# A change to a kernel

A Trainium2 kernel in raw Bass. Each change is traced through the code before it is run; then its result is given, and at the end why.

## The inputs

The reference program's inputs, by name, type and shape:

~~~text
L0_attn_hidden_states: float32 [16, 512, 256]
L0_attn_W_in: float32 [256, 1024]
L0_attn_conv_w: float32 [4, 512]
L0_attn_conv_b: float32 [512]
L0_attn_W_x: float32 [512, 48]
L0_attn_W_dt: float32 [16, 512]
L0_attn_b_dt: float32 [512]
L0_attn_A_log: float32 [512, 16]
L0_attn_D: float32 [512]
L0_attn_W_out: float32 [512, 256]
L0_ffn_w_gate: float32 [704, 256]
L0_ffn_w_up: float32 [704, 256]
L0_ffn_w_down: float32 [256, 704]
L1_attn_Wq: float32 [256, 256]
L1_attn_bq: float32 [256]
L1_attn_Wk: float32 [256, 256]
L1_attn_bk: float32 [256]
L1_attn_Wv: float32 [256, 256]
L1_attn_bv: float32 [256]
L1_attn_Wo: float32 [256, 256]
L1_attn_bo: float32 [256]
L1_ffn_base_w: float32 [256, 256]
L1_ffn_base_b: float32 [256]
L1_ffn_lora_A: float32 [256, 8]
L1_ffn_lora_B: float32 [8, 8, 256]
L1_ffn_router_w: float32 [8, 256]
L1_ffn_router_b: float32 [8]
~~~

## The kernel

This version passes the check below. Parts that the changes do not touch are left out, as marked.

~~~python
from contextlib import ExitStack
import numpy as np
import concourse.bass as bass
from concourse import mybir
F32 = mybir.dt.float32
BF16 = mybir.dt.bfloat16
I16 = mybir.dt.uint16
ALU = mybir.AluOpType
ACT = mybir.ActivationFunctionType
AX = mybir.AxisListType
P = 128
B, L, D = 16, 512, 256
T = L // P
KD = D // P
I = 704
IK = -(-I // P)
IL = I - (IK - 1) * P
QB = 16
DI = 512
C = DI // P
NS = 16
RK = 16
CONV = 4
H, HD = 16, 16
G = 4
J = H // G
E, R = 8, 8
EPS = 1e-5
MAGIC = 1.5 * 2.0 ** 22
BINADE = 2.0 ** 22 - 4.0
NUDGE = 1.0 + 2.0 ** -22
MASKED = -1e30
Q = 4
E8 = P // NS
ROUNDS = C * Q
PARTS = 2
WIDE = Q // PARTS
NU, ND, NX = 3, 2, 4
PIECES = ((0, 240), (240, 240), (480, 224))
PAIRS = ((0, 0), (0, 1), (0, 2), (1, 0), (1, 1), (2, 0))
POS = HD * len(PAIRS)
MAXROW = POS + 6
SROWS = MAXROW + 3
NPT = 8
SHARED = 2048 + NPT * 512 + 1024
FRONT = 1024 + 5 * I + IK * P
class Steps:
    def __init__(self, sem, names):
        self.sem, self.names, self.at = sem, names, 0
        self.index = {n: k + 1 for k, n in enumerate(names)}
        assert len(self.index) == len(names)
    def step(self, name):
        assert self.names[self.at] == name, (self.names[self.at], name)
        self.at = (self.at + 1) % len(self.names)
        return 1
    def after(self, run, name):
        return run * len(self.names) + self.index[name]
def after(start, steps):
    for t in steps:
        yield start + t
def weave(*threads):
    due = [next(t, None) for t in threads]
    while any(d is not None for d in due):
        k = min((d, k) for k, d in enumerate(due) if d is not None)[1]
        due[k] = next(threads[k], None)
def build(nc, a, out):
    with ExitStack() as ctx:
        def sb(name, shape, dt=F32):
            return ctx.enter_context(nc.sbuf_tensor(name, shape, dt))
        def pb(name):
            return ctx.enter_context(nc.psum_tensor(name, [P, 512], F32))
        def sem(name):
            return ctx.enter_context(nc.semaphore(name))
# ... lines 74 to 107 left out
        LAG = 2
        WORK = [(w, n) for step in range(B + LAG) for w, n in (("back", step - LAG), ("front", step), ("head", step)) if 0 <= n < B]
        FFNS = [e for e in WORK if e[0] != "head"]
        heads_before = lambda r: sum(w == "head" for w, _ in WORK[:WORK.index(FFNS[r])])
        class Norm:
            def __init__(self, tag, memory):
                self.stats = sb(f"stats_{tag}", [P, T, 6])
                self.mv = sb(f"mv_{tag}", [P, T, 2])
                self.var = sb(f"var_{tag}", [P, T])
                self.rstd = sb(f"rstd_{tag}", [P, T])
                self.hat = memory[:, 0:T * D].rearrange("p (t d) -> p t d", t=T)
                self.hat_t = memory[:, T * D:T * D + KD * L].rearrange("p (k l) -> p k l", k=KD)
                self.less, self.bias = sb(f"less_{tag}", [P, T]), sb(f"bias_{tag}", [P, T])
                self.dve = Steps(sem(f"norm_dve_{tag}"), [f"{s}{t}" for s in ("stats", "mv") for t in range(T)])
                self.pool = Steps(sem(f"norm_pool_{tag}"), ["less", "var", "rstd", "bias"])
                self.act = Steps(sem(f"norm_act_{tag}"), [f"hat{t}" for t in range(T)])
        nm, nr = Norm("m", sb("hats_m", [P, T * D + KD * L])), Norm("r", sb("hats_r", [P, T * D + KD * L]))
        QS = ["max", "scale", "nudged", "inverse", "scaled", "up", "down"]
        class Ffn:
            def __init__(self, tag, norm, memory, banks):
                def part(at, n):
                    return memory[:, at:at + n]
# ... lines 130 to 150 left out
            def bank(self, use):
                return self.banks[self.uses.index(use) % len(self.banks)]
        MB = [pb(f"m{n}") for n in range(2)]
        Y = pb("y")
        u = ctx.enter_context(nc.psum_tensor("u", [P, WIDE * L], F32))
        PG, PU, PD = [pb(n) for n in ("pg", "pu", "pd")]
        RB = [PG, PU, PD, Y]
# ... lines 158 to 160 left out
        def part(at, n):
            return shared[:, at:at + n]
        def fpart(at, n):
            return front[:, at:at + n].rearrange("p (b l) -> p b l", l=L)
# ... lines 165 to 176 left out
        gate = sb("gate", [P, 2, L])
        qh = part(0, 2 * G * L // 2).bitcast(BF16).rearrange("p (b g l) -> p b g l", b=2, g=G)
        kh = sb("kh", [P, 2, G, L], BF16)
        qk_parts = part(J * L + 2 * L, 3 * L).bitcast(BF16).rearrange("p (b w l) -> p b w l", b=2, w=3)
        va = sb("va", [P, T, H, HD + 1])
        mt = sb("mt", [P, T, G])
        mt_parts = sb("mt_parts", [P, T, 3, G], BF16)
        m_rows = sb("m_rows", [3 * G, L], BF16)
        pt = part(J * L, NPT * L).rearrange("p (n l) -> p n l", n=NPT)
        ot = part(J * L + NPT * L, L)
# ... lines 187 to 193 left out
        qk_scratch = nc.dram_tensor("qk_scratch", [4, 3, P, L], BF16, kind="Internal").ap()
        bc_scratch = nc.dram_tensor("bc_scratch", [B, 2 * NS, L], F32, kind="Internal").ap()
        dt_scratch = nc.dram_tensor("dt_scratch", [B, C, P, L], F32, kind="Internal").ap()
        dtx_scratch = nc.dram_tensor("dtx_scratch", [B, C, P, L], F32, kind="Internal").ap()
        xs_scratch = nc.dram_tensor("xs_scratch", [B, P, C, L], F32, kind="Internal").ap()
        gz_scratch = nc.dram_tensor("gz_scratch", [B, C, P, L], F32, kind="Internal").ap()
        loaded = sem("loaded")
        set_dve, set_act, set_pe, set_pool = sem("set_dve"), sem("set_act"), sem("set_pe"), sem("set_pool")
        x_loaded, stored = sem("x_loaded"), sem("stored")
        qk_saved, qk_loaded = [sem(f"qk_saved{u}") for u in range(2)], [sem(f"qk_loaded{b}") for b in range(2)]
        m_loaded = sem("m_loaded")
        bc_saved, bc_loaded = sem("bc_saved"), sem("bc_loaded")
        dt_saved, dtx_saved = [sem(f"dt_saved{b}") for b in range(2)], [sem(f"dtx_saved{b}") for b in range(2)]
# ... lines 207 to 209 left out
        PHASES = ["s0", "s1", "e0", "e1", "s2", "s3", "e2", "e3"]
        NG = T * len(PHASES) + 2
        def kind(k):
            if not 0 <= k < T * len(PHASES):
                return "", 0, 0
            return PHASES[k // T][0], int(PHASES[k // T][1]), k % T
        def units(w, t):
            n = min(G, L // ((t + 1) * P if w == "s" else L - t * P))
            return [(g, n) for g in range(0, G, n)]
        def scores_of(k):
            w, j, t = kind(k)
            return [f"{w}{j}{t}{g}" for g, _ in units(w, t)] if w else []
        def after_group(k):
            w2, j2, t2 = kind(k - 2)
            w1, j1, t1 = kind(k - 1)
            return ([f"ot{j2}"] if w2 == "e" and t2 == T - 1 else []) + ([f"p{j1}{t1}"] if w1 == "e" else []) + (
                [f"m{j1}"] if w1 == "s" and t1 == T - 1 else [])
        def act_after(k):
            w1, j1, t1 = kind(k - 1)
            return ([] if t1 < T - 1 else [f"m{j1}"] if w1 == "s" else [f"ot{j1}"] if w1 == "e" else [])
# ... lines 230 to 232 left out
        att_pe = Steps(sem("att_pe"), ["x0", "x1"] + [f"{w}{n}" for n in range(4) for w in ("qk", "rest", "last")] + [f"v{t}" for t in range(T)]
                       + [n for k in range(NG) for n in scores_of(k) + [f"{w}{g}" for w in after_group(k) for g in (range(G) if w[0] == "p" else [""])]]
                       + ["a0", "a1"] + [f"o{t}" for t in range(T)])
        att_act = Steps(sem("att_act"), ["x0", "x1"] + [n for n_ in range(4) for n in (f"one{n_}", f"two{n_}", f"three{n_}")]
                        + [n for k in range(NG) for n in (scores_of(k) if kind(k)[0] == "e" else []) + act_after(k)] + ["a0", "a1", "res0", "res1"])
        att_dve = Steps(sem("att_dve"), [f"v{t}" for t in range(T)]
# ... lines 239 to 248 left out
        scan_dve = Steps(sem("scan_dve"), [n for r in range(ROUNDS)
                                           for n in ([f"gate{r // Q - 1}"] if r >= Q and r % Q == 1 else []) + [f"{n}{r}{h}" for h in range(PARTS) for n in ("u", "scan")]]
                         + [f"gate{C - 1}"])
        scan_pool = Steps(sem("scan_pool"), [f"c{r}{h}" for r in range(ROUNDS) for h in range(PARTS)])
        CONVW = lambda tap, c: vec[:, tap * C + c:tap * C + c + 1]
        CONVB = lambda c: vec[:, 16 + c:17 + c]
        DSKIP = lambda c: vec[:, 20 + c:21 + c]
# ... lines 256 to 265 left out
        def blocks(ap):
            return ap.rearrange("p (n b) -> p n b", b=QB)
        def spread(ap, n):
            return ap.rearrange("p (n o) -> p n o", o=1).to_broadcast([P, n, QB])
        SET_QUANTISED = {"gate": 30, "up": 50, "down": 70}
        SET_DVE = 76
        n_loads = [0]
        SET_LOADS = 16 * (2 + 2 * len(PAIRS))
        block = ctx.enter_context(nc.Block())
        TILE_US = 10.5
        FFN_US = 41 + (T - 1) * TILE_US
        ATT_US = 107
        ATT_AT, LORA2_AT, BACK_US = 24, 24 + ATT_US, 48 + ATT_US
        ROUND_AT = lambda r: 13 + 11 * r
        HEAD_US, SCAN_US = 60, ROUND_AT(ROUNDS) + 26
        KEEP = {"a": 1, "back gu22": 5, "e230": 5, "lora0 x": 10, "s012": 3, "s122": 3, "s131": 3, "s230": 21, "sum1": 2, "sum10": 3,
                "sum11": 3, "sum12": 2, "sum2": 2, "sum3": 5, "sum6": 2, "sum7": 3, "sum9": 4}
        PERIOD = 298.94
        FRONT_PACE = (2.8, 5.6, 20.9, 31.3, 41.1, 54.7, 55.1, 57.3, 62.6, 82.7, 84.7, 87.1, 94.6, 98.1, 105.9, 112, 117.8, 118.3,
                      139.7, 148.3, 152.4, 170.9, 174.1, 186, 197.2, 207.7, 211.6, 215.4, 221.4, 223, 225.8, 234.2, 239.5, 253.7,
                      265.5, 270.3, 274.5, 283.4, 293.2, 293.9)
        SCAN_PACE = (273.6, 295.5, 309.3, 323.5, 333.5, 339.5, 340.3, 353, 361.4, 363.4, 383.7, 383.8, 395.6, 414.9, 417.5, 424.8,
                     430.4, 432.8, 444.3, 444.3, 451.2, 451.5, 466.3, 476.4, 482.2, 492.2, 504.2, 509.2, 513.7, 514, 541, 547.1,
                     558.8, 559.3, 567.4, 567.8, 569.2, 575, 612.5, 613.1)
        BACK_PACE = (705.5, 710.4, 713.1, 730.7, 732, 741.8, 744.9, 747.4, 754.9, 772.7, 783, 804.7, 817, 817.5, 817.9, 824,
                     835.9, 836.7, 837.5, 849, 856.4, 861, 866.6, 882.2, 888.9, 890.3, 892.8, 917.2, 918.6, 919.7, 921.4, 926.6,
                     953.6, 954.3, 955.8, 979.6, 1003.8, 1010.4, 1013.5, 1034.9)
        def GROUP_AT(k):
            return 24 + 2.2 * k
        att_events = [n for k in range(NG) for n in scores_of(k) + [w for w in after_group(k) if w[0] != "p"]]
        att_bank = {n: (PG, PU)[k % 2] for k, n in enumerate(att_events)}
        def heads(event, width, n):
            return att_bank[event][:, 0:n * width].rearrange("p (g l) -> p g l", g=n)
        def run(eng, ffn, head, scan, lora, attention):
            def first(step):
                for w, at in (("back", 0), ("front", FFN_US), ("head", 2 * FFN_US)):
                    n = step - LAG if w == "back" else step
                    if 0 <= n < B:
                        yield from after(at, head(n) if w == "head" else ffn(w == "front", FFNS.index((w, n)), WORK.index((w, n)), n))
            def second(i):
                yield from scan(i)
            def third(i):
                yield from lora(i, 2 * i, 3 * i)
                yield from after(ATT_AT, attention(i, 3 * i + 1))
                yield from after(LORA2_AT, lora(i, 2 * i + 1, 3 * i + 2))
            def paced(thread, length, pace, steps=B):
                grid = np.linspace(0, length, len(pace))
                for i in range(steps):
                    for t in thread(i):
                        yield PERIOD * i + np.interp(t, grid, pace)
            weave(paced(first, 2 * FFN_US + HEAD_US, FRONT_PACE, B + LAG), paced(second, SCAN_US, SCAN_PACE), paced(third, BACK_US, BACK_PACE))
        @block.sync
        def _(eng):
            def load(dst, src):
                n_loads[0] += 1
                eng.dma_start(dst, src).then_inc(loaded, 16)
# ... lines 322 to 354 left out
            def ffn(front, r, q, n):
                if front and n < B - 1:
                    yield FFN_US - 1
                    if n + 1 >= NX:
                        eng.wait_ge(stored, 16 * (n + 2 - NX))
                    eng.dma_start(xx[:, (n + 1) % NX, :, :], a["x"][n + 1].rearrange("(t p) d -> p t d", p=P)).then_inc(x_loaded, 16)
# ... lines 361 to 379 left out
                def load_gate(c):
                    n = C * i + c
                    if n >= 2:
                        eng.wait_ge(scan_dve.sem, scan_dve.after((n - 2) // C, f"gate{(n - 2) % C}"))
                    eng.wait_ge(gz_saved[c % 2], 16 * (2 * i + c // 2 + 1))
                    eng.dma_start(gate[:, n % 2, :], gz_scratch[i, c]).then_inc(gate_loaded[n % 2], 16)
                yield 0
                if i:
                    eng.wait_ge(scan_pool.sem, scan_pool.after(i - 1, f"c{ROUNDS - 1}{PARTS - 1}"))
                eng.wait_ge(bc_saved, 16 * (i + 1))
                for w in range(2):
                    eng.dma_start(bc[:, w, :], bc_scratch[i, w * NS:(w + 1) * NS].rearrange("s (o l) -> s o l", o=1).to_broadcast([NS, E8, L])
                                  ).then_inc(bc_loaded, 16)
                if i:
                    eng.wait_ge(scan_pe.sem, scan_pe.after(i - 1, f"o{T - 1}"))
                eng.wait_ge(xs_saved, 16 * (i + 1))
                eng.dma_start(skip[:, :, :], xs_scratch[i]).then_inc(skip_loaded, 16)
                for r in range(ROUNDS):
                    n, c = ROUNDS * i + r, r // Q
                    yield ROUND_AT(r) - 11
                    if n >= ND:
                        eng.wait_ge(scan_dve.sem, scan_dve.after((n - ND) // ROUNDS, f"scan{(n - ND) % ROUNDS}{PARTS - 1}"))
                    if r % Q == 0:
                        eng.wait_ge(dt_saved[c % 2], 64 * (2 * i + c // 2 + 1))
                        eng.wait_ge(dtx_saved[c % 2], 64 * (2 * i + c // 2 + 1))
                    def replicated(src):
                        rows = src[i, c].rearrange("(q e j) l -> q e (j l)", q=Q, j=Q)[r % Q]
                        return rows.rearrange("(o e) n -> o e n", o=1).to_broadcast([NS, E8, Q * L])
                    eng.dma_start(decay[:, n % ND, :], replicated(dt_scratch)).then_inc(decay_loaded[n % ND], 16)
                    yield ROUND_AT(r) - 10.9
                    if n >= NU:
                        eng.wait_ge(scan_pe.sem, scan_pe.after((n - NU) // ROUNDS, f"sum{(n - NU) % ROUNDS}"))
                    eng.dma_start(state[:, n % NU, :], replicated(dtx_scratch)).then_inc(state_loaded[n % NU], 16)
                    if r % Q == 2:
                        yield ROUND_AT(r) - 5
                        load_gate(c)
            def lora(i, r, q):
                if r % 2:
                    yield 23
                    eng.wait_ge(lora_act.sem, lora_act.after(r, "res1"))
                    eng.dma_start(out.rearrange("b (t p) d -> b p t d", p=P)[i], xx[:, i % NX, :, :]).then_inc(stored, 16)
            def attention(r, q):
                for n in range(4):
                    yield 13.2 + 2 * n
                    eng.wait_ge(att_act.sem, att_act.after(r, f"three{n}"))
                    eng.dma_start(qk_scratch[n].rearrange("w p l -> p w l"), qk_parts[:, n % 2, :, :]).then_inc(qk_saved[n // 2], 16)
                def load_set(j):
                    u, b, heads = j // 2, j % 2, slice(j * G, (j + 1) * G)
                    if j >= 2:
                        eng.wait_ge(att_pe.sem, att_pe.after(r, f"e{j - 2}{T - 1}0"))
                    else:
                        eng.wait_ge(qk_saved[u], 32 * (r + 1))
                    eng.dma_start(qh[POS:MAXROW, b, :, :].bitcast(I16), a["pos_q"][:, heads, :]).then_inc(qk_loaded[b], 16)
                    eng.dma_start(kh[POS:SROWS, b, :, :].bitcast(I16), a["pos_k"][:, heads, :]).then_inc(qk_loaded[b], 16)
                    if j >= 2:
                        eng.wait_ge(qk_saved[u], 32 * (r + 1))
                    for w, dst in enumerate((qh, kh)):
                        for n, pair in enumerate(PAIRS):
                            eng.dma_start(dst[n * HD:(n + 1) * HD, b, :, :],
                                          qk_scratch[2 * u + w, pair[w], b * G * HD:(b + 1) * G * HD, :].rearrange("(g c) l -> c g l", g=G)
                                          ).then_inc(qk_loaded[b], 16)
                def load_maxima(j):
                    eng.wait_ge(att_act.sem, att_act.after(r, f"m{j}"))
                    for w in range(3):
                        eng.dma_start(qh[MAXROW + w:MAXROW + w + 1, j % 2, :, :], m_rows[w * G:(w + 1) * G, :]).then_inc(m_loaded, 16)
                yield 20
                load_set(0)
                load_set(1)
                for k in range(NG):
                    w, j, t = kind(k - 1)
                    yield GROUP_AT(k) + 2.15
                    if w == "s" and t == T - 1:
                        load_maxima(j)
                    if w == "e" and t == T - 1 and j < 2:
                        load_set(j + 2)
            run(eng, ffn, head, scan, lora, attention)
            eng.wait_ge(stored, 16 * B)
        @block.gpsimd
        def _(eng):
            eng.memset(mhalf[:, :], -0.5)
            eng.memset(eps[:, :], EPS)
            eng.memset(ones[:, :], 1.0)
            eng.memset(one_row[:, :], 1.0)
            eng.memset(zero16[:, :], 0.0)
            eng.memset(gm[:, :, :], 1.0)
            eng.memset(w_x[:, :, RK:RK + 1], 0.0)
            eng.memset(va[:, :, :, :], 1.0).then_inc(set_pool, 1)
            def rstd(n, q):
                yield 3
                eng.wait_ge(n.dve.sem, n.dve.after(q, f"mv{T - 1}"))
                eng.tensor_scalar(n.less[:, :], n.mv[:, :, 0], -1.0, None, ALU.mult).then_inc(n.pool.sem, n.pool.step("less"))
                eng.tensor_tensor(n.var[:, :], n.mv[:, :, 1], eps[:, :], ALU.add).then_inc(n.pool.sem, n.pool.step("var"))
                eng.wait_ge(n.pool.sem, n.pool.after(q, "var"))
                eng.tensor_tensor(n.rstd[:, :], n.var[:, :], mhalf[:, :], ALU.pow).then_inc(n.pool.sem, n.pool.step("rstd"))
                eng.wait_ge(n.pool.sem, n.pool.after(q, "rstd"))
                eng.tensor_tensor(n.bias[:, :], n.less[:, :], n.rstd[:, :], ALU.mult).then_inc(n.pool.sem, n.pool.step("bias"))
            def ffn(front, r, q, n):
                yield from rstd(f.norm, q)
                for t in range(T):
                    yield 30.5 + TILE_US * t
                    eng.wait_ge(f.dve.sem, f.dve.after(r, f"down{t}"))
                    if t >= 2:
                        eng.wait_ge(f.pe.sem, f.pe.after(r, f"ht{t - 2}b"))
                    elif r:
                        eng.wait_ge(f.pe.sem, f.pe.after(r - 1, f"ht{T + t - 2}b"))
                    eng.tensor_tensor(blocks(f.hq[:, t % 2, :]), blocks(f.xn[:, 0:I]), spread(f.hsc[:, t % 2, :], I // QB), ALU.mult
                                      ).then_inc(f.pool.sem, f.pool.step(f"rescaled{t}"))
            def head(i):
                yield from rstd(nm, WORK.index(("head", i)))
            def scan(i):
                for r in range(ROUNDS):
                    n = ROUNDS * i + r
                    for h in range(PARTS):
                        yield ROUND_AT(r) + (9.0 * h + 9.0) / PARTS
                        st = state[:, n % NU, h * WIDE * L:(h + 1) * WIDE * L].rearrange("p (j l) -> p j l", j=WIDE)
                        if r == 0 and h == 0:
                            eng.wait_ge(bc_loaded, 32 * (i + 1))
                        m = r * PARTS + h + 1
                        eng.wait_ge(scan_dve.sem, scan_dve.after(i, f"u{m // PARTS}{m % PARTS}" if m < ROUNDS * PARTS else f"scan{r}{h}"))
                        eng.tensor_tensor(st, st, bc[:, 1:2, :].to_broadcast([P, WIDE, L]), ALU.mult
                                          ).then_inc(scan_pool.sem, scan_pool.step(f"c{r}{h}"))
            def lora(i, r, q):
                yield from rstd(nr, q)
            def attention(r, q):
                yield from rstd(nr, q)
            run(eng, ffn, head, scan, lora, attention)
        @block.scalar
        def _(eng):
            NL = 16 * n_loads[0]
# ... lines 509 to 545 left out
            def hats(n, q, x):
                yield 5
                eng.wait_ge(n.pool.sem, n.pool.after(q, "bias"))
                for t in range(T):
                    eng.activation(n.hat[:, t, :], x[:, t, :], ACT.Identity, bias=n.bias[:, t:t + 1], scale=n.rstd[:, t:t + 1]
                                   ).then_inc(n.act.sem, n.act.step(f"hat{t}"))
            def evac_hat(steps, run, pe, dst, banks):
                for k in range(KD):
                    eng.wait_ge(pe.sem, pe.after(run, f"x{k}"))
                    eng.activation(dst[:, k, :], banks[k][:, :], ACT.Copy).then_inc(steps.sem, steps.step(f"x{k}"))
            def ffn(front, r, q, n):
                x = xx[:, n % NX, :, :]
                if heads_before(r):
                    yield 4.9
                    for saved in dtx_saved:
                        eng.wait_ge(saved, 128 * heads_before(r))
                yield from hats(nm, q, x)
                yield 10.5
# ... lines 564 to 567 left out
                def tanh(t):
                    for p, (lo, width) in enumerate(PIECES):
                        yield 20.6 + p + TILE_US * t
                        eng.wait_ge(f.pe.sem, f.pe.after(r, f"gu{t}{p}"))
                        if t:
                            eng.wait_ge(f.dve.sem, f.dve.after(r, f"s{t - 1}{p}"))
                        elif r:
                            eng.wait_ge(f.dve.sem, f.dve.after(r - 1, f"s{T - 1}{p}"))
                        eng.activation(f.th[:, lo:lo + width], f.bank(f"gu{t}{p}")[:, 0:width], ACT.Tanh).then_inc(f.act.sem, f.act.step(f"th{t}{p}"))
# ... lines 577 to 656 left out
                            ins.then_inc(scan_act.sem, scan_act.step(f"decay{r}{j // WIDE}"))
                for b in range(2):
                    yield ROUND_AT(ROUNDS) + 9 + 5 * b
                    eng.wait_ge(scan_pe.sem, scan_pe.after(i, f"o{2 * b + 1}"))
                    eng.activation(xx[:, i % NX, 2 * b:2 * b + 2, :], Y[:, :].rearrange("p (t d) -> p t d", t=2), ACT.Copy
                                   ).then_inc(scan_act.sem, scan_act.step(f"res{b}"))
            def lora(i, r, q):
                yield from hats(nr, q, xx[:, i % NX, :, :])
                yield 9
                evac_hat(lora_act, r, lora_pe, nr.hat_t, (PU, PD))
                yield 12
                eng.wait_ge(lora_dve.sem, lora_dve.after(r, "less"))
                eng.activation(lx[:, :, :], lg[:, :, :], ACT.Exp).then_inc(lora_act.sem, lora_act.step("exp"))
                yield 16
                eng.wait_ge(lora_pe.sem, lora_pe.after(r, "gm"))
                eng.activation(gm_t, PU[0:E * R + 1, :], ACT.Copy).then_inc(lora_act.sem, lora_act.step("gm"))
                for b in range(2):
                    yield 19 + 2 * b
                    eng.wait_ge(lora_pe.sem, lora_pe.after(r, f"o{2 * b + 1}"))
                    eng.activation(xx[:, i % NX, 2 * b:2 * b + 2, :], (PD, PU)[b][:, :].rearrange("p (t d) -> p t d", t=2), ACT.Copy
                                   ).then_inc(lora_act.sem, lora_act.step(f"res{b}"))
            def attention(r, q):
                yield from hats(nr, q, xx[:, r % NX, :, :])
                yield 9
                evac_hat(att_act, r, att_pe, nr.hat_t, (PU, PD))
                for n in range(4):
                    for w, name in enumerate(("one", "two", "three")):
                        yield 11 + 2 * n + 0.8 * w
                        eng.wait_ge(att_pe.sem, att_pe.after(r, f"{('qk', 'rest', 'last')[w]}{n}"))
                        if w == 0:
                            if n >= 2:
                                eng.wait_ge(qk_saved[0], 32 * (r + 1))
                            elif r:
                                eng.wait_ge(qk_saved[1], 32 * r)
                        eng.activation(qk_parts[:, n % 2, w, :], (PG, PU)[n % 2][:, :], ACT.Identity, bias=bias_qk[:, n % 2, n // 2:n // 2 + 1]
                                       ).then_inc(att_act.sem, att_act.step(f"{name}{n}"))
                def save_maxima(j):
                    eng.wait_ge(att_pe.sem, att_pe.after(r, f"m{j}"))
                    if j or r:
                        eng.wait_ge(m_loaded, 48 * (J * r + j))
                    eng.activation(m_rows[:, :], att_bank[f"m{j}"][0:3 * G, :], ACT.Copy).then_inc(att_act.sem, att_act.step(f"m{j}"))
                def save_sums(j):
                    eng.wait_ge(att_pe.sem, att_pe.after(r, f"p{j}{T - 1}{G - 1}"))
                    if j:
                        eng.wait_ge(att_pe.sem, att_pe.after(r, f"ot{j - 1}"))
                    elif r:
                        eng.wait_ge(att_pe.sem, att_pe.after(r - 1, f"ot{J - 1}"))
                    eng.activation(ot, PD[:, :], ACT.Copy).then_inc(att_act.sem, att_act.step(f"ot{j}"))
                for k in range(NG):
                    w, j, t = kind(k)
                    for g, n in units(w, t) if w == "e" else ():
                        yield GROUP_AT(k) + 0.5 * g + 0.3
                        eng.wait_ge(att_pe.sem, att_pe.after(r, f"e{j}{t}{g}"))
                        jj, tt = divmod(j * T + t - NPT // G, T)
                        if jj >= 0:
                            eng.wait_ge(att_pe.sem, att_pe.after(r, f"p{jj}{tt}{g + n - 1}"))
                        elif r:
                            eng.wait_ge(att_pe.sem, att_pe.after(r - 1, f"p{J + jj}{tt}{g + n - 1}"))
                        slot, width = (t * G + g) % NPT, L - t * P
                        eng.activation(pt[:, slot:slot + n, 0:width], heads(f"e{j}{t}{g}", width, n), ACT.Exp
                                       ).then_inc(att_act.sem, att_act.step(f"e{j}{t}{g}"))
                    yield GROUP_AT(k) + 2.1
                    w, j, t = kind(k - 1)
                    if w == "s" and t == T - 1:
                        save_maxima(j)
                    if w == "e" and t == T - 1:
                        save_sums(j)
                for k in range(KD):
                    yield 99.5 + 0.5 * k
                    eng.wait_ge(att_pe.sem, att_pe.after(r, f"a{k}"))
                    eng.activation(nr.hat_t[:, k, :], (PG, PU)[k][:, :], ACT.Copy).then_inc(att_act.sem, att_act.step(f"a{k}"))
                for b in range(2):
                    yield 103 + 2 * b
                    eng.wait_ge(att_pe.sem, att_pe.after(r, f"o{2 * b + 1}"))
                    eng.activation(xx[:, r % NX, 2 * b:2 * b + 2, :], (PD, PG)[b][:, :].rearrange("p (t d) -> p t d", t=2), ACT.Copy
                                   ).then_inc(att_act.sem, att_act.step(f"res{b}"))
            run(eng, ffn, head, scan, lora, attention)
        @block.tensor
        def _(eng):
            n = 0
            def free(n):
                if n >= 4:
                    eng.wait_ge(set_act, 1 + n - 3)
            eng.wait_ge(loaded, 16 * n_loads[0])
            for w, which in enumerate(("gate", "up")):
                eng.wait_ge(set_dve, SET_QUANTISED[which])
                src = raw[which].rearrange("p (k d) -> p k d", k=IK)
                for k in range(KD):
                    for lo, hi in ((0, 4), (4, IK)):
# ... lines 746 to 776 left out
            def keep(site):
                bank = Y if mine["y"] else PD if mine["pd"] else None
                for _ in range(KEEP.get(site, 0) if bank is not None else 0):
                    eng.matmul(bank[:, :].rearrange("p (o l) -> p o l", o=L // P), zero16[:, :],
                               minus16[:, :].rearrange("p (o l) -> p o l", o=1).to_broadcast([P, L // P, P]),
                               start=False, stop=False, skip_group_check=True)
            def hat_transposes(n, steps, banks):
                for k in range(KD):
                    for t in range(T):
                        mm = eng.transpose(banks[k][:, t * P:(t + 1) * P], n.hat[:, t, k * P:(k + 1) * P], ident[:, :])
                    mm.then_inc(steps.sem, steps.step(f"x{k}"))
            def ffn(front, r, q, n):
# ... lines 789 to 793 left out
                def free(use):
                    before = f.uses.index(use) - len(f.banks)
                    if before >= 0:
                        user = f.uses[before]
                        if user[0] == "x":
                            eng.wait_ge(f.act.sem, f.act.after(r, user))
                        elif user[0] == "g":
                            eng.wait_ge(f.dve.sem, f.dve.after(r, f"h{user[2:]}"))
                        elif user[0] == "h":
                            eng.wait_ge(f.act.sem, f.act.after(r, f"{user}a"))
                        else:
                            eng.wait_ge(f.act.sem, f.act.after(r, f"res{user[2:]}"))
                def gate_up(t):
                    for p, (lo, width) in enumerate(PIECES):
                        yield 19 + p + TILE_US * t
                        if t == 0 and p == 0:
                            eng.wait_ge(f.act.sem, f.act.after(r, "x1"))
                        keep(f"{own} gu{t}{p}")
                        free(f"gu{t}{p}")
                        for k in range(KD):
                            mm = eng.matmul(f.bank(f"gu{t}{p}")[:, 0:2 * width], f.norm.hat_t[:, k, t * P:(t + 1) * P],
                                            w_gu[:, k, 2 * lo:2 * (lo + width)], start=(k == 0), stop=(k == KD - 1))
                        mm.then_inc(f.pe.sem, f.pe.step(f"gu{t}{p}"))
# ... lines 817 to 848 left out
                def project(m, bank):
                    for k in range(KD):
                        mm = eng.matmul(bank[:, :], w_in[:, k, m * P:(m + 1) * P], nm.hat_t[:, k, :], start=(k == 0), stop=(k == KD - 1))
                    mm.then_inc(head_pe.sem, head_pe.step(f"in{m}"))
# ... lines 853 to 945 left out
            def attention(r, q):
# ... lines 947 to 950 left out
                for n in range(4):
                    yield 10 + 2 * n
                    keep(f"qk{n}")
                    if n == 0:
                        eng.wait_ge(att_act.sem, att_act.after(r, "x1"))
                    if n >= 2:
                        eng.wait_ge(att_act.sem, att_act.after(r, f"three{n - 2}"))
                    u, weights = n // 2, (w_q, w_k)[n % 2]
                    for k in range(KD):
                        mm = eng.matmul((PG, PU)[n % 2][:, :], weights[:, k, u * P:(u + 1) * P], nr.hat_t[:, k, :],
                                        start=(k == 0), stop=(k == KD - 1))
                    mm.then_inc(att_pe.sem, att_pe.step(f"qk{n}"))
                    for w, name in enumerate(("rest", "last")):
                        yield 10.8 + 2 * n + 0.8 * w
                        keep(f"{name}{n}")
                        eng.wait_ge(att_act.sem, att_act.after(r, f"{('one', 'two')[w]}{n}"))
                        eng.matmul((PG, PU)[n % 2][:, :], minus16[:, :], qk_parts[:, n % 2, w, :], start=False, stop=True, skip_group_check=True
                                   ).then_inc(att_pe.sem, att_pe.step(f"{name}{n}"))
                for t in range(T):
                    yield 18 + t
                    keep(f"v{t}")
                    if t == 1:
                        eng.wait_ge(att_act.sem, att_act.after(r, "three2"))
                    if t >= 2:
                        eng.wait_ge(att_dve.sem, att_dve.after(r, f"v{t - 2}"))
                    for k in range(KD):
                        mm = eng.matmul((PD, PG)[t % 2][:, 0:D], nr.hat_t[:, k, t * P:(t + 1) * P], w_v[:, k, :],
                                        start=(k == 0), stop=(k == KD - 1))
                    mm.then_inc(att_pe.sem, att_pe.step(f"v{t}"))
                def free(event):
                    before = att_events.index(event) - 2
                    if before >= 0:
                        user = att_events[before]
                        if user[0] == "s":
                            eng.wait_ge(att_dve.sem, att_dve.after(r, user))
                        elif user[0] == "o":
                            eng.wait_ge(att_dve.sem, att_dve.after(r, f"att{user[2]}"))
                        else:
                            eng.wait_ge(att_act.sem, att_act.after(r, user))
                def scores(w, j, t, g, n):
                    event, b = f"{w}{j}{t}{g}", j % 2
                    width = (t + 1) * P if w == "s" else L - t * P
                    keep(event)
                    free(event)
                    if t == 0 and g == 0:
                        if w == "s":
                            eng.wait_ge(qk_loaded[b], SET_LOADS * (2 * r + j // 2 + 1))
                        else:
                            eng.wait_ge(m_loaded, 48 * (J * r + j + 1))
                    for h in range(n):
                        out = heads(event, width, n)[:, h, :]
                        if w == "s":
                            eng.matmul(out, qh[0:MAXROW, b, g + h, t * P:(t + 1) * P], kh[0:MAXROW, b, g + h, 0:width], start=(h == 0), stop=True, skip_group_check=True)
                        else:
                            eng.matmul(out, kh[0:SROWS, b, g + h, t * P:(t + 1) * P], qh[0:SROWS, b, g + h, t * P:L],
                                       start=(h == 0), stop=True, skip_group_check=True)
                    first, mask = (t * P, mask_q) if w == "s" else (0, mask_k)
                    eng.matmul(heads(event, width, n)[:, :, first:first + P], ident16[:, :],
                               mask[:, :].rearrange("p (o l) -> p o l", o=1).to_broadcast([P, n, P]), start=False, stop=True, skip_group_check=True
                               ).then_inc(att_pe.sem, att_pe.step(event))
                def maxima(j):
                    keep(f"m{j}")
                    eng.wait_ge(att_dve.sem, att_dve.after(r, f"md{j}"))
                    free(f"m{j}")
                    for t in range(T):
                        mm = eng.matmul(att_bank[f"m{j}"][0:3 * G, t * P:(t + 1) * P], mt_parts[:, t, :, :].rearrange("p w g -> p (w g)"),
                                        ident16[:, :], start=True, stop=True)
                    mm.then_inc(att_pe.sem, att_pe.step(f"m{j}"))
                def values(j, t):
                    keep(f"p{j}{t}")
                    mine["pd"] = False
                    for g in range(G):
                        n = units("e", t)[0][1]
                        eng.wait_ge(att_act.sem, att_act.after(r, f"e{j}{t}{g // n * n}"))
                        if t == 0 and g == 0 and j:
                            eng.wait_ge(att_act.sem, att_act.after(r, f"ot{j - 1}"))
                        eng.matmul(PD[32 * g:32 * g + HD + 1, t * P:L], va[:, t, j * G + g, :], pt[:, (t * G + g) % NPT, 0:L - t * P],
                                   start=(t == 0), stop=True, skip_group_check=True,
                                   tile_position=(0, 32 * g)).then_inc(att_pe.sem, att_pe.step(f"p{j}{t}{g}"))
                    mine["pd"] = t < T - 1
                def transpose_sums(j):
                    keep(f"ot{j}")
                    eng.wait_ge(att_act.sem, att_act.after(r, f"ot{j}"))
                    free(f"ot{j}")
                    for t in range(T):
                        mm = eng.transpose(att_bank[f"ot{j}"][:, t * P:(t + 1) * P], ot[:, t * P:(t + 1) * P], ident[:, :])
                    mm.then_inc(att_pe.sem, att_pe.step(f"ot{j}"))
                    mine["pd"] = True
                for k in range(NG):
                    for g, n in units(kind(k)[0], kind(k)[2]) if kind(k)[0] else ():
                        yield GROUP_AT(k) + 0.5 * g
                        if k == 0 and g == 0:
                            mine["pd"] = True
                            eng.wait_ge(att_dve.sem, att_dve.after(r, f"v{T - 1}"))
# ... lines 1045 to 1060 left out
                for t in range(T):
                    yield 101 + t
                    mine["pd"] = False
                    keep(f"o{t}")
                    eng.wait_ge(att_act.sem, att_act.after(r, "a1"))
                    cols = (PD, PG)[t // 2][:, t % 2 * D:(t % 2 + 1) * D]
                    for k in range(KD):
# ... lines 1068 to 1073 left out
        def _(eng):
# ... lines 1075 to 1121 left out
            def mark(name):
                at[0] += 1
                return set_dve, 1
            def wait(name=None):
                eng.wait_ge(set_dve, at[0])
# ... lines 1127 to 1153 left out
            def norm(n, q, x):
                yield 0
                for t in range(T):
                    eng.bn_stats(n.stats[:, t, :], x[:, t, :]).then_inc(n.dve.sem, n.dve.step(f"stats{t}"))
                eng.wait_ge(n.dve.sem, n.dve.after(q, f"stats{T - 1}"))
                eng.memset(pause[:, :], 0.0)
                for t in range(T):
                    eng.bn_aggr(n.mv[:, t, :], n.stats[:, t, :]).then_inc(n.dve.sem, n.dve.step(f"mv{t}"))
            def ffn(front, r, q, n):
                x = xx[:, n % NX, :, :]
                yield 0
                if front and n:
                    eng.wait_ge(x_loaded, 16 * n)
                if not front:
# ... lines 1168 to 1173 left out
                def free():
                    if r:
                        eng.wait_ge(f.pool.sem, f.pool.after(r - 1, f"rescaled{T - 1}"))
                    heads = heads_before(r)
                    if heads:
                        eng.wait_ge(xs_saved, 16 * heads)
                        for b in range(2):
                            eng.wait_ge(dt_saved[b], 128 * heads)
                            eng.wait_ge(gz_saved[b], 32 * heads)
# ... lines 1183 to 1186 left out
                def hidden(t):
# ... lines 1188 to 1198 left out
                    for _ in quantise_rows(f.hh[:, :], None, f.xn[:, 0:I], I, f.hsc[:, t % 2, :], (sm[0], sm[2], sm[3]),
                                           lambda s: (f.dve.sem, f.dve.step(f"{s}{t}")), lambda s: eng.wait_ge(f.dve.sem, f.dve.after(r, f"{s}{t}")),
                                           f.size[:, 0:I], lambda: eng.wait_ge(f.act.sem, f.act.after(r, f"size{t}")),
                                           free=lambda: t and eng.wait_ge(f.pool.sem, f.pool.after(r, f"rescaled{t - 1}"))):
                        yield 27.8 + TILE_US * t
                for t in range(T):
# ... lines 1205 to 1250 left out
            def scan(i):
                def finish(c):
                    n = C * i + c
                    eng.wait_ge(scan_pe.sem, scan_pe.after(i, f"sum{Q * c + Q - 1}"))
                    eng.wait_ge(gate_loaded[n % 2], 16 * (n // 2 + 1))
                    eng.tensor_tensor(skip[:, c, :], Y[:, :], gate[:, n % 2, :], ALU.mult).then_inc(scan_dve.sem, scan_dve.step(f"gate{c}"))
                for r in range(ROUNDS):
                    n = ROUNDS * i + r
                    if r >= Q and r % Q == 1:
                        yield ROUND_AT(r) - 1
                        finish(r // Q - 1)
# ... lines 1262 to 1280 left out
            def lora(i, r, q):
                x = xx[:, i % NX, :, :]
                yield 0
                if r % 2:
                    eng.wait_ge(att_act.sem, att_act.after(i, "res1"))
                else:
                    eng.wait_ge(f.act.sem, f.act.after(FFNS.index(("back", i)), f"res{T - 1}"))
# ... lines 1288 to 1297 left out
                def each(n):
                    return l1[:, n, :].rearrange("p (t o) -> p t o", o=1).to_broadcast([P, T, E])
# ... lines 1300 to 1312 left out
            def attention(r, q):
                yield 0
                eng.wait_ge(lora_act.sem, lora_act.after(2 * r, "res1"))
                yield from norm(nr, q, xx[:, r % NX, :, :])
                for t in range(T):
                    yield 19 + t
                    if t == 0 and r:
                        eng.wait_ge(att_pe.sem, att_pe.after(r - 1, f"p{J - 1}{T - 1}{G - 1}"))
                    eng.wait_ge(att_pe.sem, att_pe.after(r, f"v{t}"))
                    eng.tensor_tensor(va[:, t, :, 0:HD], (PD, PG)[t % 2][:, 0:D].rearrange("p (h r) -> p h r", r=HD),
                                      bv[:, :].rearrange("p (h r) -> p h r", r=HD), ALU.add).then_inc(att_dve.sem, att_dve.step(f"v{t}"))
                def split_maxima(j):
                    eng.wait_ge(att_dve.sem, att_dve.after(r, f"s{j}{T - 1}{G - 1}"))
                    if j:
                        eng.wait_ge(att_pe.sem, att_pe.after(r, f"m{j - 1}"))
                    elif r:
                        eng.wait_ge(att_pe.sem, att_pe.after(r - 1, f"m{J - 1}"))
                    eng.tensor_copy(mt_parts[:, :, 0, :], mt[:, :, :]).then_inc(att_dve.sem, att_dve.step(f"ma{j}"))
                    eng.wait_ge(att_dve.sem, att_dve.after(r, f"ma{j}"))
                    eng.tensor_tensor(mt[:, :, :], mt[:, :, :], mt_parts[:, :, 0, :], ALU.subtract).then_inc(att_dve.sem, att_dve.step(f"mb{j}"))
                    eng.wait_ge(att_dve.sem, att_dve.after(r, f"mb{j}"))
                    eng.tensor_copy(mt_parts[:, :, 1, :], mt[:, :, :]).then_inc(att_dve.sem, att_dve.step(f"mc{j}"))
                    eng.wait_ge(att_dve.sem, att_dve.after(r, f"mc{j}"))
                    eng.tensor_tensor(mt_parts[:, :, 2, :], mt[:, :, :], mt_parts[:, :, 1, :], ALU.subtract
                                      ).then_inc(att_dve.sem, att_dve.step(f"md{j}"))
                def divide(j):
                    o = att_bank[f"ot{j}"][:, :].rearrange("p (t g c) -> p t g c", t=T, g=G)
                    eng.wait_ge(att_pe.sem, att_pe.after(r, f"ot{j}"))
                    eng.reciprocal(rec[:, :, :], o[:, :, :, HD]).then_inc(att_dve.sem, att_dve.step(f"rec{j}"))
                    eng.wait_ge(att_dve.sem, att_dve.after(r, f"rec{j}"))
                    eng.tensor_tensor(nr.hat[:, :, j * G * HD:(j + 1) * G * HD].rearrange("p t (g c) -> p t g c", g=G), o[:, :, :, 0:HD],
                                      rec[:, :, :].rearrange("p t (g o) -> p t g o", o=1).to_broadcast([P, T, G, HD]), ALU.mult
                                      ).then_inc(att_dve.sem, att_dve.step(f"att{j}"))
                for k in range(NG):
                    w, j, t = kind(k)
                    if w == "s":
                        for g, n in units(w, t):
                            yield GROUP_AT(k) + 0.5 * g + 0.3
                            if t == 0 and g == 0 and j:
                                eng.wait_ge(att_dve.sem, att_dve.after(r, f"md{j - 1}"))
                            eng.wait_ge(att_pe.sem, att_pe.after(r, f"s{j}{t}{g}"))
                            eng.tensor_reduce(mt[:, t, g:g + n], heads(f"s{j}{t}{g}", (t + 1) * P, n), AX.X, ALU.max,
                                              negate=True).then_inc(att_dve.sem, att_dve.step(f"s{j}{t}{g}"))
                        if t == T - 1:
                            yield GROUP_AT(k) + 1.85
                            split_maxima(j)
                    for w in after_group(k):
                        if w[0] == "o":
                            yield GROUP_AT(k) + 1.9
                            divide(int(w[2]))
# ... lines 1363 to 1371 left out
    def rows(*each):
        full = np.stack([np.broadcast_to(e, (H, L)) for e in each]).astype(np.float32)
        return np.ascontiguousarray((full.view(np.uint32) >> 16).astype(np.uint16))
# ... lines 1375 to 1383 left out
_INS = {
# ... lines 1385 to 1391 left out
def kernel(**inputs):
# ... lines 1393 to 1398 left out
    for short, array in given.items():
        arrays[f"in_{short}_dram"] = array
        args[short] = nc.dram_tensor(f"in_{short}_dram", array.shape, mybir.dt.from_np(array.dtype), kind="ExternalInput").ap()
    out = nc.dram_tensor("out_0_dram", (B, L, D), F32, kind="ExternalOutput").ap()
# ... lines 1403 to 1406 left out
~~~

## The check

Each version is built for the chip and then run in the instruction-level simulator with its race detector on. The run must end, and the outputs must be finite and agree with the reference within bounds. A version can fail by a data race, a semaphore race, a deadlock, NaN or inf, wrong values, a read of memory that it has not written, or a refusal by the build. The simulator fills memory that was never written with NaN and refuses most reads of bytes that still belong to an earlier tile.

## Change 1, to the kernel above

~~~diff
--- before.py
+++ after.py
@@ -419,10 +419,6 @@
                     eng.wait_ge(lora_act.sem, lora_act.after(r, "res1"))
                     eng.dma_start(out.rearrange("b (t p) d -> b p t d", p=P)[i], xx[:, i % NX, :, :]).then_inc(stored, 16)
             def attention(r, q):
-                for n in range(4):
-                    yield 13.2 + 2 * n
-                    eng.wait_ge(att_act.sem, att_act.after(r, f"three{n}"))
-                    eng.dma_start(qk_scratch[n].rearrange("w p l -> p w l"), qk_parts[:, n % 2, :, :]).then_inc(qk_saved[n // 2], 16)
                 def load_set(j):
                     u, b, heads = j // 2, j % 2, slice(j * G, (j + 1) * G)
                     if j >= 2:
@@ -438,18 +434,12 @@
                             eng.dma_start(dst[n * HD:(n + 1) * HD, b, :, :],
                                           qk_scratch[2 * u + w, pair[w], b * G * HD:(b + 1) * G * HD, :].rearrange("(g c) l -> c g l", g=G)
                                           ).then_inc(qk_loaded[b], 16)
-                def load_maxima(j):
-                    eng.wait_ge(att_act.sem, att_act.after(r, f"m{j}"))
-                    for w in range(3):
-                        eng.dma_start(qh[MAXROW + w:MAXROW + w + 1, j % 2, :, :], m_rows[w * G:(w + 1) * G, :]).then_inc(m_loaded, 16)
                 yield 20
                 load_set(0)
                 load_set(1)
                 for k in range(NG):
                     w, j, t = kind(k - 1)
                     yield GROUP_AT(k) + 2.15
-                    if w == "s" and t == T - 1:
-                        load_maxima(j)
                     if w == "e" and t == T - 1 and j < 2:
                         load_set(j + 2)
             run(eng, ffn, head, scan, lora, attention)
@@ -690,11 +680,16 @@
                                 eng.wait_ge(qk_saved[1], 32 * r)
                         eng.activation(qk_parts[:, n % 2, w, :], (PG, PU)[n % 2][:, :], ACT.Identity, bias=bias_qk[:, n % 2, n // 2:n // 2 + 1]
                                        ).then_inc(att_act.sem, att_act.step(f"{name}{n}"))
+                    eng.wait_ge(att_act.sem, att_act.after(r, f"three{n}"))
+                    eng.dma_start(qk_scratch[n].rearrange("w p l -> p w l"), qk_parts[:, n % 2, :, :]).then_inc(qk_saved[n // 2], 16)
                 def save_maxima(j):
                     eng.wait_ge(att_pe.sem, att_pe.after(r, f"m{j}"))
                     if j or r:
                         eng.wait_ge(m_loaded, 48 * (J * r + j))
                     eng.activation(m_rows[:, :], att_bank[f"m{j}"][0:3 * G, :], ACT.Copy).then_inc(att_act.sem, att_act.step(f"m{j}"))
+                    eng.wait_ge(att_act.sem, att_act.after(r, f"m{j}"))
+                    for w in range(3):
+                        eng.dma_start(qh[MAXROW + w:MAXROW + w + 1, j % 2, :, :], m_rows[w * G:(w + 1) * G, :]).then_inc(m_loaded, 16)
                 def save_sums(j):
                     eng.wait_ge(att_pe.sem, att_pe.after(r, f"p{j}{T - 1}{G - 1}"))
                     if j:
@@ -706,6 +701,9 @@
                     w, j, t = kind(k)
                     for g, n in units(w, t) if w == "e" else ():
                         yield GROUP_AT(k) + 0.5 * g + 0.3
+                        if j == 0 and t == 0 and g == 0:
+                            for saved in qk_saved:
+                                eng.wait_ge(saved, 32 * (r + 1))
                         eng.wait_ge(att_pe.sem, att_pe.after(r, f"e{j}{t}{g}"))
                         jj, tt = divmod(j * T + t - NPT // G, T)
                         if jj >= 0:
~~~

### Trace

1. Hunks in order.
 - Sync `attention`: the loop saving `qk_parts` to `qk_scratch[0..3]` (`qk_saved[0..1]`) goes, with its waits on `three0`..`three3`.
 - Sync: `load_maxima` and its call go (reads `m_rows`, writes `qh` rows 102..104, +48 on `m_loaded`), with its wait on `m{j}`.
 - Scalar: the same save is issued after `three{n}`.
 - Scalar `save_maxima`: the three row DMAs follow `m{j}`.
 - Scalar, before `e000`: waits on both `qk_saved` at 32(r+1).

2. Does each DMA source land before the DMA starts? `eng.wait_ge(att_act.sem, att_act.after(r, f"three{n}"))` comes after the third activation carrying that increment. Program order alone would not suffice for a DMA; this wait covers it. The earlier `one{n}` and `two{n}` are in the same ordered step sequence. For the maxima, the wait on `m{j}` does the same for `m_rows`.

3. Is `qk_parts[:, n % 2]` reused too early? At r=0, n=0 and 1 fill halves 0 and 1. At n=2, `eng.wait_ge(qk_saved[0], 32 * (r + 1))` needs 32, two full DMAs, both already issued on Scalar. n=3 needs the same 32. At r=1, n=0 waits `qk_saved[1]` at 32, the saves n=2,3 of r=0. At r=15 the values are 512 and 480. Only full sums are waited on, so partial DMA completions cannot satisfy them.

4. `pt` starts at J*L=2048 and `qk_parts` at J*L+2L=3072, so the exponentials of slots 2 to 4 overwrite saved parts. Could a save of n=2 or 3 still be reading? The unit sequence at e, t=0 is g=0,1,2,3 with n=1; the new wait at g=0 precedes the first write and requires 32(r+1) on both semaphores. All later exponentials follow on Scalar. No overlap remains.

5. Sync formerly passed `three3` before `load_set(0)`. Now it needs only `qk_saved[0]`, hence `three1`. What can be touched early? Sets 0 and 1 have u=0 and read `qk_scratch[0]` and `[1]` only, both complete at 32(r+1). Destinations are `qh` rows 0..101 and `kh`. The previous run's readers are PE score matmuls, which precede `qk0` of this run on PE and complete before `one0`. Scalar and PE work for n=2,3 uses `hat_t`, `qk_parts`, PG and PU, none in `qh` (words 0..2047) or `kh`. Other names placed in `shared`, apart from `pt` and `ot`, lie in left-out lines; constants and lora are partly left out. Printed lora use ends before attention through `lora_act.after(2 * r, "res1")`.

6. Sets 2 and 3: `load_set(2)` waits `e030`, then `qk_saved[1]` at 32(r+1), then reads scratch 2 and 3. Phase e, t=3 has width 128 and n=4, so `e030` is its only unit and the name exists. This part is unchanged.

7. Scratch overwrite across queues: can run r+1 save into `qk_scratch[n]` while set loads of run r still read? PE waited `SET_LOADS * (2 * r + j // 2 + 1)` for every j before its scores. The next `qk0` is later on PE, and Scalar waits for it. The loss of the common Sync queue exposes nothing.

8. Maxima rows: the writes go to `qh[102:105]`, disjoint from set rows up to 101. For j=2 they reuse buffer 0, last read by `e030`; phases s0 s1 e0 e1 s2 put `m2` after it on PE, and Scalar waited `m2`. For j=0 of the next run, `e2` is likewise older. `m_rows` is rewritten only after `m_loaded` at 48(Jr+j): 48, 96, 144, then 192 for r=1. PE waits 48(Jr+j+1) before `e{j}00`. Each batch of 48 is issued after the preceding total arrived, so no foreign increments can meet a wait.

9. Deadlock? Scalar waits on saves already on its queue, and on its own earlier activations. The saves need nothing from Sync. Sync `load_set(0)` needs `qk_saved[0]`, issued at about time 13 against 20. Scalar's `m0` comes at GROUP_AT(4)+2.1 and PE's `e000` at GROUP_AT(8), so the maxima DMAs precede their consumer. Sync only loses waits; its remaining events keep their paced times.

10. Legality: the Trainium skill gives SP and ACT both as hardware descriptor issuers, plain copies allowed. Dtypes are BF16 on both sides, all operands SBUF or DRAM. Inner `w` in `save_maxima` is local. Steps are not reordered, since no `step` call was added.

11. Weighing: the riskiest new situation is saves on Scalar with `pt` aliasing `qk_parts`; the loop over `qk_saved` before `e000` closes it. The earlier start of `load_set(0)` is closed by the 32(r+1) sum and PE order, with residual doubt in the unprinted `shared` layout. The forecast is a pass.

Verdict before the run: it passes the check (chance of passing: 90 in 100).

### Result

The version failed with a data race.

~~~text
PsumBankConflict: PSUM bank conflict (core 0): PE WRITE(pu) and the earlier Activation READ(pu) both use PSUM bank 6, partitions 0-31, and nothing orders them: the earlier instruction is Activation instruction #4453 and engine PE is only synchronized with Activation instructions through #4452.
Prior Instruction I-14749 : ACT Activation wait:S[att_pe]>=2774 out=[dt.bfloat16@shared_set+8704:[[14336, 128], [1, 512]]] in=[dt.float32@pu_set:[[512, 128], [1, 512]], dt.float32@bias_qk_set+3:[[4, 128], [1, 1]], 1, 0] func=ActivationFunctionType.Identity  update:S[att_act]++1
Current Instruction I-32109 :  PE Matmult out=[dt.float32@pu_set:[[512, 128], [1, 256]]] in=[dt.bfloat16@kh_set:[[4096, 102], [1, 256]], dt.bfloat16@shared_set+128:[[14336, 102], [1, 128]]] start_tensor_calc=True stop_tensor_calc=True tile_size=(128, 128) tile_position=(0, 0) 
~~~

## Trying a fix

The current instruction is PE's first matmul of `s010` (`shared_set+128`, width 256), in PU. The prior one, Activation #4453, is `three3`: output offset 8704 = 2·3072 + 1536 + 1024, bias offset 3. PE knows only #4452, `two3`, through `last3`. `free("s010")` waits for nothing, since its index is 1. Before, Sync passed `three3` ahead of `load_set(0)`, so PE's `qk_loaded` wait carried that order. Removing the Sync save loop left that set needing only `qk_saved[0]`, hence `three1`; step 5 checked memory, not this bank. PE must wait on `three3` before `s010`. The `k == 0` entry block already holds the bank wait on `v3`, and a direct wait there does not depend on DMA routing. PG is covered by `three2` and `v3`; later events have `free`.

~~~diff
--- before.py
+++ after.py
@@ -1040,4 +1040,5 @@
                         if k == 0 and g == 0:
                             mine["pd"] = True
+                            eng.wait_ge(att_act.sem, att_act.after(r, "three3"))
                             eng.wait_ge(att_dve.sem, att_dve.after(r, f"v{T - 1}"))
                         scores(*kind(k), g, n)
~~~

The wait puts every PE score write after the last Activation read of PU, in all 16 runs. It closes no cycle within `attention`: there `three3` needs only `last3`, already issued on PE, and the completed saves of `qk_saved[0]`. Later `att_act` increments follow in Scalar order, so the count is safe. The remaining risk is another order that Sync's old waits supplied to a left-out line or an alias in `shared`; the printed uses show none, so a pass is likely. Chance of passing: 88 in 100.

The patched version passed the check.

The pass confirms that naming `three3` on PE closes the reported pair; the patched version was not run on a chip. It cures the fault and keeps the moved DMAs. `s000` writes PG, so its wait is a little early; directly before `s010` would also do. The forecast's "the last Activation read of PU" is false: `heads(f"e{j}{t}{g}", width, n)` is read there later, guarded by `free`. Its doubt about left-out lines stays a guess.

## Why change 1 failed

A PSUM bank needs an order between a TensorE write and a ScalarE read. The Trainium skill says that the two at once in one bank and quadrant raise `PSUM_COLLISION` and spoil the read. A chip is exposed whenever they overlap, and the matmul could overwrite PU unread. The planned times, 18.6 and 26.2, order only each engine's code. Earlier runs were likely ordered by other work woven into PE's stream; the wait 2774 = 15·184 + 14 is r=15.

The trace in hindsight. Step 5 compared "`hat_t`, `qk_parts`, PG and PU" with the SBUF destinations of Sync's DMAs and never followed `qk_loaded` on to PE, whose first scores write PG and PU. Step 9's "Sync only loses waits" serves for deadlock, but step 5 asked what the lost waits had ordered only for the sources and destinations of the set loads, and no step asked it for the PSUM banks that PE writes next. Step 11 repeats the error where it calls the earlier start of `load_set(0)` closed, and step 7's "exposes nothing" is too wide for the same reason.

The printed code shows the gap: `if before >= 0` skips the first two events, and in the failing version no printed PE wait names `three3`. The patched version adds that one name.

A smaller slip in step 9: `qk_saved[0]` needs the save after `three1`, nominally at 14.6, not about 13.

To carry over. When DMAs move to another queue and waits leave the old one, list each removed wait and follow every semaphore that queue later raises to its waiters, checking all memory that those waiters touch from there on, PSUM banks included, as well as the DMA's own buffers. First uses that a `free` helper skips, where another engine used the memory before, need an order from elsewhere, such as a wait that names the earlier use or one that carries it.
